# A change to a kernel

A Trainium2 kernel in raw Bass. Each change is traced through the code before it is run; then its result is given, and at the end why.

## The inputs

From the reference program:

~~~python
kernel_name = 'mk_decoder_postln_d1_seqx_r4_4b4b1f'
~~~

The reference program's inputs, by name, type and shape:

~~~text
x: float32 [4, 512, 512]
ctx_1024: float32 [4, 512, 256]
L0_attn_Wq: float32 [512, 512]
L0_attn_Wk: float32 [512, 512]
L0_attn_Wv: float32 [512, 512]
L0_attn_Wo: float32 [512, 512]
L0_xattn_Wq: float32 [128, 256]
L0_xattn_bq: float32 [128]
L0_xattn_Wk: float32 [128, 256]
L0_xattn_bk: float32 [128]
L0_ffn_gate_w: float32 [8, 512]
L0_ffn_W: float32 [512, 512]
L0_ffn_atoms: float32 [64, 4096]
L0_ffn_expert_atom_weights: float32 [8, 64]
L0_ffn_importance: float32 [8, 4096]
L0_ffn_mask_idx: int32 [4096]
~~~

## The kernel

This version passes the check below. Parts that the changes do not touch are left out, as marked.

~~~python
from contextlib import ExitStack
import concourse.bass as bass
from concourse import mybir
P = 128
B, T, D = 4, 512, 512
# ... lines 6 to 13 stand in the diff
COLS = T + T - P
SLOTS = 8
C, DX = 256, 128
CC = C // P
E, ATOMS, NS = 8, 64, 4096
CHUNKS = NS // P
EG = 4
TOK = B * T
TT = TOK // P
J = 2 * TOK // P + E - 1
ZERO_COLS, ZERO_REP = 256, 16
ZERO_DMAS = D * D * E // (P * ZERO_COLS * ZERO_REP)
# ... lines 26 to 33 left out
AX = mybir.AxisListType
Q_PART = (0, 0, 0, 1, 1, 2)
K_PART = (0, 1, 2, 0, 1, 0)
NP_ = len(Q_PART)
ROWS = NP_ * DK
MROWS = ROWS + 3
class Common:
    def __init__(self, nc, ctx):
        sb = lambda name, shape, dt: ctx.enter_context(nc.sbuf_tensor(name, shape, dt))
# ... lines 43 to 96 stand in the diff
        place = at
        if step[0] in kinds:
            sharing = [n for n in range(at + 1, len(plan)) if plan[n][0] in kinds + others][:2]
            place = min(at + by, sharing[1] - 1 if len(sharing) == 2 else len(plan))
        out.append((place, at, step))
    return [step for *_, step in sorted(out)]
def attention(nc, c, x_t, wq_t, wk_t, wv_t, parts_dram, o_dram, idx_row, idx_col, atoms, eaw, imp_t, s_dram):
    plan = attention_plan()
    general = [s for s in plan if s[0] in ("proj_q", "proj_k", "proj_v", "max_t", "o_t", "entry_w", "entry_v", "entry_s")]
    bank_of = {s: (n % 2, n // 2) for n, s in enumerate(general)}
    s_order = {s: n for n, s in enumerate(s for s in plan if s[0] == "score_max")}
    vector_plan = later(plan, ("proj_q", "proj_k", "o_t", "entry_v", "entry_s"), ("proj_v", "max_t", "entry_w"), 4)
    p_order = {s: n for n, s in enumerate(s for s in plan if s[0] in ("proj_q", "proj_k"))}
    with ExitStack() as ctx:
        sb = lambda name, shape, dt: ctx.enter_context(nc.sbuf_tensor(name, shape, dt))
        sem = lambda name: ctx.enter_context(nc.semaphore(name))
        x_raw = sb("x_raw", [P, KC, T], F32)
        x_hi = sb("x_hi", [P, KC, T], F32R)
# ... lines 115 to 123 stand in the diff
        rest = sb("rest", [P, T], F32)
# ... lines 125 to 131 stand in the diff
        mask = sb("mask", [P, 2, P], BF16)
        mask_e = sb("mask_e", [P, 2, P], BF16)
        id_b = sb("id_b", [P, P], BF16)
        row_i = sb("row_i", [P, EG * P], I32)
        col_i, col_f = sb("col_i", [P, CHUNKS], I32), sb("col_f", [P, CHUNKS], F32)
        same = sb("same", [P, EG, P], F32)
        after = sb("after", [P, P], BF16)
        earlier = sb("earlier", [P, P], BF16)
        atom_sb = sb("atom_sb", [ATOMS, EG * P], F32)
        imp = sb("imp", [P, CHUNKS, E], F32)
        ew, ew_t = sb("ew", [E, ATOMS], F32), sb("ew_t", [ATOMS, E], F32)
        st = sb("st", [E, 4], F32)
        value = sb("value", [P, EG, E], F32)
        e_value = sb("e_value", [P, CHUNKS, E], F32)
        e_index = sb("e_index", [P, CHUNKS], I32)
        dup = sb("dup", [P, CHUNKS], F32)
        place_i, high_i = sb("place_i", [P, CHUNKS], I32), sb("high_i", [P, CHUNKS], I32)
        place, spare_i, spare = sb("place", [P, CHUNKS], F32), sb("spare_i", [P, CHUNKS], I32), sb("spare", [P, CHUNKS], F32)
        ps_g = [ctx.enter_context(nc.psum_tensor(f"ps_g{i}", [P, T], F32)) for i in range(2)]
        ps_s = [ctx.enter_context(nc.psum_tensor(f"ps_s{i}", [P, T], F32)) for i in range(2)]
        ps_e = [ctx.enter_context(nc.psum_tensor(f"ps_e{i}", [P, T], F32)) for i in range(3)]
        ps_o = ctx.enter_context(nc.psum_tensor("ps_o", [P, T], F32))
        w_loaded = [sem(f"w_loaded{i}") for i in range(3)]
        w_hi_done, w_lo_done = sem("w_hi_done"), sem("w_lo_done")
        x_loaded, x_hi_done, x_lo_done = sem("x_loaded"), sem("x_hi_done"), sem("x_lo_done")
        const_done, ones_done, fill_done, o_cleared = sem("const_done"), sem("ones_done"), sem("fill_done"), sem("o_cleared")
        g_full = [sem(f"g_full{i}") for i in range(2)]
# ... lines 159 to 166 stand in the diff
        pv_done, o_copied, den_done, norm_done = (
            sem("pv_done"), sem("o_copied"), sem("den_done"), sem("norm_done"))
        o_stored = [sem(f"o_stored{i}") for i in range(2)]
        eaw_in, imp_in, col_in, row_in, atoms_in = sem("eaw_in"), sem("imp_in"), sem("col_in"), sem("row_in"), sem("atoms_in")
        eaw_max, eaw_exp, imp_exp, soft_done = sem("eaw_max"), sem("eaw_exp"), sem("imp_exp"), sem("soft_done")
        entry_link, same_done, dup_done, entry_ready = sem("entry_link"), sem("same_done"), sem("dup_done"), sem("entry_ready")
        zeroed, entry_added = sem("zeroed"), sem("entry_added")
        block = ctx.enter_context(nc.Block())
        def wait_full(eng, step):
            bank, nth = bank_of[step]
            eng.wait_ge(g_full[bank], nth + 1)
            return ps_g[bank]
        def wait_free(eng, step):
            bank, nth = bank_of[step]
            eng.wait_ge(g_free[bank], nth + 1)
# ... lines 182 to 197 stand in the diff
                sp.dma_start(row_i[:], idx_row[g * EG * P:(g + 1) * EG * P].partition_broadcast(P)).then_inc(row_in, 16)
                if g:
                    wait_full(sp, ("entry_v", g - 1))
                sp.dma_start(atom_sb[:], atoms[:, g * EG * P:(g + 1) * EG * P]).then_inc(atoms_in, 16)
            for i, w in enumerate((wq_t, wk_t, wv_t)):
# ... lines 203 to 205 left out
            sp.dma_start(ew[:], eaw).then_inc(eaw_in, 16)
# ... lines 207 to 209 left out
            for step in plan:
                kind, r = step[:2]
                if kind == "split_x" and r + 1 < B:
                    sp.wait_ge(x_hi_done, r + 1)
                    sp.wait_ge(x_lo_done, r + 1)
                    sp.dma_start(x_raw[:], x_t[r + 1].rearrange("(k p) t -> p k t", p=P)).then_inc(x_loaded, 16)
# ... lines 216 to 231 stand in the diff
                        rows = D * D // ZERO_DMAS
                        for n in range(ZERO_DMAS):
                            sp.dma_start(s_dram[n * rows:(n + 1) * rows].rearrange("(p a b) e -> p a (b e)", p=P, a=ZERO_REP),
                                         c.zeros[:].unsqueeze(1).broadcast_to([P, ZERO_REP, ZERO_COLS])).then_inc(zeroed, 16)
# ... lines 236 to 246 stand in the diff
            sp.wait_ge(entry_added, 16 * CHUNKS)
        @block.gpsimd
        def _(pool):
            pool.memset(c.id_f[:], 0.0).then_inc(fill_done, 1)
# ... lines 251 to 254 left out
            pool.affine_select(out=c.id_f[:], in_=c.id_f[:], compare_op=ALU.not_equal, fill=1.0, base=0,
# ... lines 256 to 266 left out
            pool.wait_ge(const_done, 6)
            pool.memset(c.zeros[:], 0.0).then_inc(const_done, 1)
# ... lines 269 to 287 stand in the diff
                        pool.tensor_tensor(x_lo[:, k], x_raw[:, k], x_hi[:, k].bitcast(F32), ALU.subtract)
                    pool.drain().then_inc(x_lo_done, 1)
        @block.scalar
        def _(act):
# ... lines 292 to 296 left out
                    act.activation(x_hi[:], x_raw[:], ACT.Copy).then_inc(x_hi_done, 1)
            for step in plan:
# ... lines 299 to 305 stand in the diff
                    ps = wait_full(act, step)
                    if no >= 2:
                        act.wait_ge(part_stored[no % 2], 16 * (no // 2))
                    act.activation(parts[:, no % 2, 0], ps[:], ACT.Copy, scale=scale).then_inc(part1_done, 1)
                if kind == "proj_v":
# ... lines 311 to 319 stand in the diff
                    act.activation(imp[:], imp[:], ACT.Exp, scale=-1.0).then_inc(imp_exp, 1)
                if kind == "score_exp":
                    head = HR * r + step[2]
# ... lines 323 to 326 left out
                    for half, (c0, c1) in enumerate(((0, T), (T, COLS))):
                        e = 2 * head + half
                        act.wait_ge(e_full, e + 1)
                        act.activation(probs[:, head % SLOTS, c0:c1], ps_e[e % 3][:, 0:c1 - c0], ACT.Exp).then_inc(exp_done, 1)
                if kind == "pv":
                    g = GROUPS * r + step[2]
                    act.wait_ge(pv_done, g + 1)
                    if g >= 1:
                        wait_full(act, ("o_t", (g - 1) // GROUPS, (g - 1) % GROUPS))
                    act.activation(o_sb[:], ps_o[:], ACT.Copy).then_inc(o_copied, 1)
        @block.vector
        def _(dve):
# ... lines 339 to 343 left out
            dve.memset(ps_o[:], 0.0).then_inc(o_cleared, 1)
            dve.memset(k_st[ROWS:P], 1.0).then_inc(ones_done, 1)
            for i in range(3):
                dve.wait_ge(w_hi_done, i + 1)
                dve.tensor_tensor(w_lo[:, i], w_raw[:, i], w_hi[:, i].bitcast(F32), ALU.subtract).then_inc(w_lo_done, 1)
                if i == 0:
                    dve.wait_ge(x_hi_done, 1)
                    dve.tensor_tensor(x_lo[:], x_raw[:], x_hi[:].bitcast(F32), ALU.subtract).then_inc(x_lo_done, 1)
            for step in vector_plan:
                kind, r = step[:2]
                if kind in ("proj_q", "proj_k"):
                    no, scale = p_order[step], DK ** -0.5 if kind == "proj_q" else 1.0
                    slot = no % 2
                    ps = ps_g[bank_of[step][0]]
                    dve.wait_ge(part1_done, no + 1)
                    if no:
                        dve.wait_ge(part3_done, no)
                    dve.scalar_tensor_tensor(out=rest[:], in0=ps[:], scalar=scale, in1=parts[:, slot, 0],
                                             op0=ALU.mult, op1=ALU.subtract).then_inc(g_free[bank_of[step][0]], 1)
                    wait_free(dve, step)
                    dve.tensor_copy(parts[:, slot, 1], rest[:]).then_inc(part2_done, 1)
                    dve.wait_ge(part2_done, no + 1)
                    dve.tensor_tensor(parts[:, slot, 2], rest[:], parts[:, slot, 1], ALU.subtract).then_inc(part3_done, 1)
                if kind == "score_max":
                    s, (i, a) = s_order[step], step[2:]
                    per = 4 if i == 0 else 2
                    width = T // per
# ... lines 371 to 378 stand in the diff
                        h = per * a + n
# ... lines 380 to 386 stand in the diff
                    if r:
                        dve.wait_ge(m_stacked[(r - 1) % 2], 48 * ((r - 1) // 2 + 1))
                    n = TILES * HR
                    dve.tensor_copy(m_part[:, 0], ps[0:n, 0:P]).then_inc(m_step, 1)
                    dve.wait_ge(m_step, 4 * r + 1)
                    dve.tensor_tensor(m_rest[:], ps[0:n, 0:P], m_part[:, 0], ALU.subtract).then_inc(g_free[bank], 1)
                    wait_free(dve, step)
# ... lines 394 to 402 stand in the diff
                    dve.tensor_scalar(ew[:], ew[:], st[:, 2:3], None, ALU.mult).then_inc(soft_done, 1)
                    dve.wait_ge(imp_exp, 1)
                    link(dve.tensor_scalar(imp[:], imp[:], 1.0, None, ALU.add))
# ... lines 406 to 408 left out
                    link(dve.tensor_scalar(place_i[:], col_i[:], D - 1, D.bit_length() - 1, ALU.bitwise_and, ALU.logical_shift_left))
                    link(dve.tensor_scalar(high_i[:], col_i[:], D.bit_length() - 1, None, ALU.logical_shift_right))
                    link(dve.tensor_copy(place[:], high_i[:]))
                    link(dve.tensor_copy(spare[:], place_i[:]))
                    link(dve.tensor_tensor(place[:], place[:], spare[:], ALU.add))
                    link(dve.tensor_copy(spare[:], spare_i[:]))
                    link(dve.tensor_tensor(spare[:], spare[:], place[:], ALU.subtract))
                    ps = wait_full(dve, step)
                    dve.tensor_copy(ew_t[:], ps[0:ATOMS, 0:E]).then_inc(g_free[bank_of[step][0]], 1)
                if kind == "entry_v":
                    dve.wait_ge(row_in, 16 * (r + 1))
                    if r:
                        wait_full(dve, ("entry_s", r - 1))
                    dve.tensor_tensor(same[:], row_i[:].rearrange("p (c s) -> p c s", s=P),
                                      col_f[:, EG * r:EG * (r + 1)].unsqueeze(2).broadcast_to([P, EG, P]), ALU.is_equal).then_inc(same_done, 1)
                    ps = wait_full(dve, step)
                    dve.tensor_tensor(value[:].rearrange("p c e -> p (c e)"), ps[:, 0:EG * E],
                                      imp[:, EG * r:EG * (r + 1)].rearrange("p c e -> p (c e)"), ALU.mult).then_inc(g_free[bank_of[step][0]], 1)
                    dve.wait_ge(same_done, r + 1)
                    for n in range(EG):
                        if EG * r + n:
                            dve.wait_ge(dup_done, EG * r + n)
                        dve.tensor_tensor_reduce(out=earlier[:], in0=same[:, n], in1=after[:], scale=1.0, scalar=0.0, op0=ALU.mult,
                                                 op1=ALU.max, accum_out=dup[:, EG * r + n:EG * r + n + 1]).then_inc(dup_done, 1)
                if kind == "entry_s":
                    own = slice(EG * r, EG * (r + 1))
                    ps = wait_full(dve, step)
                    dve.tensor_copy(e_value[:, own].rearrange("p c e -> p (c e)"), ps[:, 0:EG * E]).then_inc(g_free[bank_of[step][0]], 1)
                    dve.wait_ge(dup_done, EG * (r + 1))
                    link(dve.tensor_tensor(dup[:, own], dup[:, own], spare[:, own], ALU.mult))
                    wait_free(dve, step)
                    dve.tensor_tensor(e_index[:, own], dup[:, own], place[:, own], ALU.add).then_inc(entry_ready, 1)
                if kind == "o_t":
# ... lines 442 to 444 left out
                    dve.reciprocal(r_den[:, g % 2], heads[:, :, :, DK]).then_inc(den_done, 1)
# ... lines 446 to 448 left out
                    for i in range(TILES):
                        last = dve.tensor_tensor(
                            o_n[:, r % 2, i, step[2] * 64:(step[2] + 1) * 64].rearrange("p (h d) -> p h d", h=4),
                            heads[:, i, :, 0:DK], r_den[:, g % 2, i].unsqueeze(2).broadcast_to([P, 4, DK]), ALU.mult)
                        if i == TILES - 1:
                            last.then_inc(norm_done, 1)
# ... lines 455 to 457 left out
        def _(pe):
# ... lines 459 to 464 left out
            for step in plan:
                kind, r = step[:2]
# ... lines 467 to 503 stand in the diff
                        pe.wait_ge(ones_done, 1)
                    if h == 0:
                        pe.wait_ge(m_stacked[r % 2], 48 * (r // 2 + 1))
                    for half in range(2):
                        e = 2 * (HR * r + h) + half
                        if e >= 3:
# ... lines 510 to 517 stand in the diff
                        if c1 == T:
                            right = right.unsqueeze(1).broadcast_to([P, 2, 2 * P])
                            mm = pe.matmul(ps_e[e % 3][:].rearrange("p (a w) -> p a w", a=2), id_b[:], right, start=False, stop=True, skip_group_check=True)
                        else:
                            for a0, width in ((0, 2 * P), (2 * P, P)):
                                mm = pe.matmul(ps_e[e % 3][:, a0:a0 + width], id_b[:], right[:, 0:width], start=False,
                                               stop=True, skip_group_check=True)
                        mm.then_inc(e_full, 1)
                if kind == "entry_w":
                    ps, full = take_bank(step)
                    pe.wait_ge(soft_done, 1)
                    pe.transpose(ps[0:ATOMS, 0:E], ew[:], c.id_f[0:E, 0:E]).then_inc(full, 1)
                if kind == "entry_v":
                    ps, full = take_bank(step)
                    pe.wait_ge(atoms_in, 16 * (r + 1))
                    if r == 0:
                        wait_free(pe, ("entry_w", 0))
                    for n in range(EG):
                        mm = pe.matmul(ps[:, n * E:(n + 1) * E], atom_sb[:, n * P:(n + 1) * P], ew_t[:], start=True, stop=True)
                    mm.then_inc(full, 1)
                if kind == "entry_s":
                    ps, full = take_bank(step)
                    pe.wait_ge(same_done, r + 1)
                    wait_free(pe, ("entry_v", r))
                    for n in range(EG):
                        mm = pe.matmul(ps[:, n * E:(n + 1) * E], same[:, n], value[:, n], start=True, stop=True)
                    mm.then_inc(full, 1)
                if kind == "pv":
                    g = GROUPS * r + step[2]
# ... lines 547 to 550 left out
                        pe.wait_ge(o_copied, g)
                    for j in range(TILES):
# ... lines 553 to 559 stand in the diff
                if kind == "o_t":
                    g = GROUPS * r + step[2]
                    ps, full = take_bank(step)
                    pe.wait_ge(o_copied, g + 1)
                    for i in range(TILES):
                        mm = pe.transpose(ps[:, i * P:(i + 1) * P], o_sb[:, i * P:(i + 1) * P], c.id_f[:])
                    mm.then_inc(full, 1)
def cross_plan():
    def maps(b):
        return [("qx", b), ("kx", b)] + rows("energy", b) + turned("a_t", b)
    def turned(kind, b):
        return [(kind, b, k) for k in range(KC)]
    def rows(kind, b):
        return [(kind, b, i) for i in range(TILES)]
    plan = maps(0) + turned("o_t", 0) + rows("o_proj", 0)
# ... lines 575 to 583 left out
def cross(nc, c, x, o_dram, ctx_t, wxq_t, wxk_t, bxq, bxk, wo_t, w_t, gate_t, x2_dram, base, logits):
    plan = cross_plan()
# ... lines 586 to 590 left out
    with ExitStack() as ctx:
        sb = lambda name, shape, dt: ctx.enter_context(nc.sbuf_tensor(name, shape, dt))
        sem = lambda name: ctx.enter_context(nc.semaphore(name))
# ... lines 594 to 614 left out
        ps = [ctx.enter_context(nc.psum_tensor(f"ps_c{i}", [P, T], F32)) for i in range(8)]
        wo_in, wf_in, wx_in, g_in = sem("wo_in"), sem("wf_in"), sem("wx_in"), sem("g_in")
        w_hi_done, w_lo_done, half_done = sem("cw_hi_done"), sem("cw_lo_done"), sem("half_done")
        full = [sem(f"c_full{i}") for i in range(8)]
# ... lines 619 to 633 left out
        for step in plan:
# ... lines 635 to 638 left out
        def _(sp):
# ... lines 640 to 644 left out
            sp.dma_start(on_sb[:, 0], o_dram[0].rearrange("(i p) f -> p i f", p=P)).then_inc(on_in[0], 16)
# ... lines 646 to 650 left out
            sp.dma_start(on_sb[:, 1], o_dram[1].rearrange("(i p) f -> p i f", p=P)).then_inc(on_in[1], 16)
            sp.dma_start(x_sb[:, 1], x[1].rearrange("(i p) f -> p i f", p=P)).then_inc(x_in[1], 16)
            for step in plan:
# ... lines 654 to 660 left out
                if kind == "o_proj" and step[2] == TILES - 1 and b + 2 < B:
                    sp.wait_ge(t_lo_done, KC * (turn_no[("o_t", b)] + 1))
                    sp.dma_start(on_sb[:, b % 2], o_dram[b + 2].rearrange("(i p) f -> p i f", p=P)).then_inc(on_in[b % 2], 16)
# ... lines 664 to 667 left out
            sp.wait_ge(x2_stored, 16 * B)
        @block.gpsimd
        def _(pool):
# ... lines 671 to 685 left out
        def _(act):
# ... lines 687 to 696 left out
            for step in plan:
# ... lines 698 to 709 left out
                if kind == "energy":
# ... lines 711 to 715 left out
                    act.activation(e_sb[:, i], ps[bank][:], ACT.Exp, bias=n_mx[:, i:i + 1],
                                   accum_out=a_sum[:, i:i + 1]).then_inc(free[bank], 1)
# ... lines 718 to 723 left out
                if kind in ("o_t", "x1_t", "x2_t"):
                    n, k = turn_no[step[:2]], step[2]
                    act.wait_ge(full[bank], nth + 1)
                    if n >= 2 and k == 0:
                        last = {"o_t": ("o_proj", TILES - 1), "x1_t": ("mix", TILES - 1), "x2_t": ("x2_w", TILES - 1)}
                        name, at = last[turns[n - 2][0]]
# ... lines 730 to 739 left out
        def _(dve):
# ... lines 741 to 804 left out
        def _(pe):
# ... lines 806 to 818 left out
            for n, step in enumerate(plan):
# ... lines 820 to 825 left out
                if kind in ("qx", "kx"):
# ... lines 827 to 829 left out
                    for m, (s, t, k) in enumerate((s, t, k) for s, t in three for k in range(CC)):
                        mm = pe.matmul(out[:], (wx_hi, wx_lo)[s][:, w, k], (c_hi, c_lo)[t][:, k], start=m == 0, stop=m == 3 * CC - 1)
# ... lines 832 to 866 left out
                if kind == "logit_t":
                    lb, _ = bank_of[("logit", b)]
                    pe.wait_ge(free[lb], frees[("logit", b)])
                    for i in range(TILES):
                        mm = pe.transpose(out[:, i * P:(i + 1) * P], lg_sb[:, i * P:(i + 1) * P], c.id_f[:])
                mm.then_inc(full[bank], 1)
def experts(nc, c, s_dram, x2_dram, y_dram, base, logits, out):
    with ExitStack() as ctx:
        sb = lambda name, shape, dt: ctx.enter_context(nc.sbuf_tensor(name, shape, dt))
        sem = lambda name: ctx.enter_context(nc.semaphore(name))
        XG, Y, HALF = 4, 3, D // 2
# ... lines 878 to 886 left out
        before, ones = sb("before", [P, P], F32), sb("ones", [P, P], F32)
# ... lines 888 to 905 left out
        ps = [ctx.enter_context(nc.psum_tensor(f"ps_x{i}", [P, T], F32)) for i in range(8)]
        PS_T, PS_Y = ps[0:3], ps[3:6]
# ... lines 908 to 922 left out
        def _(sp):
            for k in range(2 * KC):
# ... lines 925 to 927 left out
                rows = s_dram[(k // 2) * P * D:(k // 2 + 1) * P * D].rearrange("(p r) e -> p (r e)", p=P)
# ... lines 929 to 938 left out
        def _(pool):
# ... lines 940 to 952 left out
            for j in range(J):
                if j >= XG:
                    pool.wait_ge(t_full, j - XG + 1)
                pool.indirect_dma_start(out=xg[:, j % XG], out_offset=None, in_=x2_dram,
                                        in_offset=bass.IndirectOffsetOnAxis(ap=pair_token[:, j:j + 1], axis=0)
# ... lines 958 to 960 left out
            for i in range(TT):
                for n in range(2):
                    if i:
                        pool.wait_ge(added, 2 * (i - 1) + n + 1)
                    pool.indirect_dma_start(out=yg[:, n], out_offset=None, in_=y_dram,
                                            in_offset=bass.IndirectOffsetOnAxis(ap=slot_i[:, n, i:i + 1], axis=0)
# ... lines 967 to 971 left out
        def _(act):
# ... lines 973 to 995 left out
        def _(dve):
# ... lines 997 to 1070 left out
            for i in range(TT):
# ... lines 1072 to 1074 left out
                for m in range(2):
                    dve.wait_ge(y_gathered[m], 16 * (i + 1))
                    dve.scalar_tensor_tensor(out=slot, in0=yg[:, m], scalar=w_top[:, m, i:i + 1], in1=base[:, i] if m == 0 else slot,
                                             op0=ALU.mult, op1=ALU.add).then_inc(added, 1)
# ... lines 1079 to 1083 left out
                dve.tensor_scalar(var_e[:, i:i + 1], mv[:, i, 1:2], EPS, None, ALU.add).then_inc(var_done, 1)
# ... lines 1085 to 1088 left out
        def _(pe):
# ... lines 1090 to 1097 left out
            def turn(j):
# ... lines 1099 to 1101 left out
                for k in range(KC):
                    mm = pe.transpose(PS_T[j % 3][:, k * P:(k + 1) * P], xg[:, j % XG, k * P:(k + 1) * P], c.id_f[:])
                mm.then_inc(t_full, 1)
            turn(0)
            pe.wait_ge(s_lo_done, 2 * KC)
            for j in range(J):
# ... lines 1108 to 1114 left out
                for m, (s, u, k) in enumerate(terms):
                    right = (s_hi, s_lo)[u][:, k, bass.ds(expert, 1), :].rearrange("p o n -> p (o n)")
                    mm = pe.matmul(PS_Y[j % 3][:], (l_hi, l_lo)[s][:, j % 2, k * P:(k + 1) * P], right,
                                   start=m == 0, stop=m == len(terms) - 1)
                mm.then_inc(y_full, 1)
def decoder_layer(nc, a, out):
    dram = lambda name, shape, dt: nc.dram_tensor(name, shape, dt, kind="Internal").ap()
    parts_dram = dram("parts_dram", [2, ROUNDS, 3, FR, T], BF16)
    o_dram = dram("o_dram", [B, T, D], F32)
    s_dram = dram("s_dram", [D * D + NS, E], F32)
    x2_dram = dram("x2_dram", [TOK, D], F32)
    y_dram = dram("y_dram", [J * P, D], F32)
    with ExitStack() as ctx:
        c = Common(nc, ctx)
        attention(nc, c, a["x_t"], a["wq_t"], a["wk_t"], a["wv_t"], parts_dram, o_dram,
                  a["idx_row"], a["idx_col"], a["atoms"], a["expert_atom_weights"], a["importance_t"], s_dram)
        base = ctx.enter_context(nc.sbuf_tensor("base", [P, TT, D], F32))
        logits = ctx.enter_context(nc.sbuf_tensor("logits", [P, TT, E], F32))
        cross(nc, c, a["x"], o_dram, a["ctx_t"], a["wxq_t"], a["wxk_t"], a["bxq"], a["bxk"], a["wo_t"], a["w_t"],
              a["gate_t"], x2_dram, base, logits)
        experts(nc, c, s_dram, x2_dram, y_dram, base, logits, out)
def kernel(x, ctx_1024, L0_attn_Wq, L0_attn_Wk, L0_attn_Wv, L0_attn_Wo, L0_xattn_Wq, L0_xattn_bq, L0_xattn_Wk,
           L0_xattn_bk, L0_ffn_gate_w, L0_ffn_W, L0_ffn_atoms, L0_ffn_expert_atom_weights, L0_ffn_importance,
           L0_ffn_mask_idx):
    import numpy as np
    import concourse.bacc as bacc
# ... lines 1141 to 1147 stand in the diff
        "wxq_t": lay(n(L0_xattn_Wq).T), "wxk_t": lay(n(L0_xattn_Wk).T),
        "bxq": lay(n(L0_xattn_bq).reshape(DX, 1)), "bxk": lay(n(L0_xattn_bk).reshape(DX, 1)),
        "gate_t": lay(n(L0_ffn_gate_w).T), "w_t": lay(n(L0_ffn_W).T), "atoms": lay(n(L0_ffn_atoms)),
        "expert_atom_weights": lay(n(L0_ffn_expert_atom_weights)),
        "importance_t": lay(n(L0_ffn_importance).reshape(E, CHUNKS, P).transpose(2, 1, 0).reshape(P, CHUNKS * E)),
        "idx_row": lay(n(L0_ffn_mask_idx)), "idx_col": lay(n(L0_ffn_mask_idx).reshape(CHUNKS, P).T),
# ... lines 1154 to 1156 left out
    out = nc.dram_tensor("out", [TOK, D], F32, kind="ExternalOutput").ap()
    decoder_layer(nc, a, out)
    r = run_bass_kernel_spmd(nc, [{f"in_{k}": v for k, v in arrays.items()}], core_ids=[0])
    return r.results[0]["out"].reshape(B, T, D)
~~~

## The check

Each version is built for the chip and then run in the instruction-level simulator with its race detector on. The run must end, and the outputs must be finite and agree with the reference within bounds. A version can fail by a data race, a semaphore race, a deadlock, NaN or inf, wrong values, a read of memory that it has not written, or a refusal by the build. The simulator fills memory that was never written with NaN and refuses most reads of bytes that still belong to an earlier tile. The race detector takes semaphore waits and drains, with what follows from them, as order. Queue order serves between TensorE's matmuls and transposes, except in the row-tile case below; on another engine it does not order a compute instruction's write after an earlier compute instruction's read, whatever the distance. It also counts as data races, when nothing orders them, two engines on one PSUM bank and 32-partition quadrant, reads included; two matmuls from different row tiles of one tiling mode into one bank and quadrant; and two Pool instructions in which different Q7 cores both read or both write the same 16 partitions, the cores being counted from each operand's start partition. A wait on an engine's compute instruction covers its earlier compute instructions. Most reads of SBUF or PSUM bytes last written under another tensor's name are refused, padding included.

## Change 1, to the kernel above

~~~diff
--- before.py
+++ after.py
@@ -6,8 +6,10 @@
 HEADS, DK = 32, 16
 KC = D // P
 TILES = T // P
-ROUNDS = 2 * B
-HR = HEADS // 2
+PER_BATCH = 4
+ROUNDS = PER_BATCH * B
+HR = HEADS // PER_BATCH
+STACKS = 4
 FR = HR * DK
 GROUPS = HR // 4
 BLOCKS = 2 * TILES - 1
@@ -43,54 +45,25 @@
         self.id_f = sb("id_f", [P, P], F32)
         self.zeros = sb("zeros", [P, ZERO_COLS], F32)
 def attention_plan():
-    s_items = [(0, a) for a in range(HR // 4)] + [(i, a) for i in range(1, TILES) for a in range(HR // 2)]
-    def project(kinds, r):
-        return [(k, r, n) for k in kinds for n in range(TILES if k == "proj_v" else 2)]
-    def spread(steps, among):
-        out, done = [], 0
-        for n, item in enumerate(among):
-            out.append(item)
-            until = len(steps) * (n + 1) // len(among)
-            out += steps[done:until]
-            done = until
-        return out
-    plan = [("split_x", 0)] + project(("proj_q", "proj_k", "proj_v"), 0) + project(("proj_q",), 1)
-    plan += spread(project(("proj_k", "proj_v"), 1), [("score_max", 0, *s) for s in s_items])
-    plan.append(("max_t", 0))
-    groups = 0
+    at = []
     for r in range(ROUNDS):
-        ahead = []
-        if r + 2 < ROUNDS:
-            ahead = project(("proj_q", "proj_k"), r + 2)
-            if r % 2 == 0:
-                plan.append(("split_x", r // 2 + 1))
-        if r == 0:
-            ahead.insert(1, ("entry_w", 0))
-        for n in range(2 if 1 <= r <= CHUNKS // EG // 2 else 0):
-            ahead.insert(3 * n + 1, ("entry_v", groups))
-            ahead.insert(3 * n + 3, ("entry_s", groups))
-            groups += 1
-        put = 0
-        maxima, done = ([("score_max", r + 1, *s) for s in s_items] if r + 1 < ROUNDS else []), 0
-        first, last = 4, HR - 2
-        start = 3 if r % 2 == 0 else 0
-        for n in range(HR):
-            plan.append(("score_exp", r, n))
-            until = len(maxima) * min(max(n + 1 - first, 0), last - first) // (last - first)
-            plan += maxima[done:until]
-            done = until
-            until = len(ahead) * max(n + 1 - start, 0) // (HR - start)
-            plan += ahead[put:until]
-            put = until
-            if n >= 5 and n % 4 == 1:
-                plan.append(("pv", r, n // 4 - 1))
-            if n >= 7 and n % 4 == 3:
-                plan.append(("o_t", r, n // 4 - 1))
-            if n == HR - 2 and r + 1 < ROUNDS:
-                plan.append(("max_t", r + 1))
-        tail = project(("proj_v",), r + 2) if r + 2 < ROUNDS else []
-        plan += tail[0:0] + [("pv", r, GROUPS - 1)] + tail[0:1] + [("o_t", r, GROUPS - 1)] + tail[1:]
-    return plan
+        t = HR * r
+        at += [(t + n, "score_exp", r, n) for n in range(HR)]
+        s_items = [(0, a) for a in range(HR // 4)] + [(i, a) for i in range(1, TILES) for a in range(HR // 2)]
+        at += [(t - HR - 3 + HR * k / len(s_items), "score_max", r, *s) for k, s in enumerate(s_items)]
+        at.append((t - 2.5, "max_t", r))
+        at += [(t - 18.2, "proj_q", r), (t - 16.2, "proj_k", r)]
+        if r % 2 == 0:
+            at += [(t - 10.4 + n, "proj_v", r, n) for n in range(TILES)]
+        if r % PER_BATCH == 0:
+            at.append((t - 21.8, "split_x", r // PER_BATCH))
+        for g in range(GROUPS):
+            at += [(t + 4 * g + 5.6, "pv", r, g), (t + 4 * g + 7.3, "o_t", r, g)]
+    at += [(19.1, "entry_in", 0), (21.1, "entry_w", 0)]
+    for g in range(CHUNKS // EG):
+        at += [(24.3 + 5 * g, "entry_v", g), (26.7 + 5 * g, "entry_s", g)]
+        at += [(31.3 + 5 * g + n, "scatter", EG * g + n) for n in range(EG)]
+    return [tuple(step) for _, *step in sorted(at, key=lambda s: s[0])]
 def later(plan, kinds, others, by):
     out = []
     for at, step in enumerate(plan):
@@ -115,9 +88,9 @@
         x_lo = sb("x_lo", [P, KC, T], F32R)
         w_hi = sb("w_hi", [P, 3, KC, D], F32R)
         w_lo = sb("w_lo", [P, 3, KC, D], F32R)
-        q_st = sb("q_st", [P, 2, HR, T], BF16)
-        k_st = sb("k_st", [P, 2, HR, T], BF16)
-        v_sb = sb("v_sb", [P, 2, TILES, HR, DK + 1], F32)
+        q_st = sb("q_st", [P, STACKS, HR, T], BF16)
+        k_st = sb("k_st", [P, STACKS, HR, T], BF16)
+        v_sb = sb("v_sb", [P, 2, TILES, 2 * HR, DK + 1], F32)
         probs = sb("probs", [P, SLOTS, COLS], F32)
         w_raw = probs[:, 0:7, :].rearrange("p s c -> p (s c)")[:, 0:3 * KC * D].rearrange("p (w k n) -> p w k n", w=3, k=KC)
         parts = sb("parts", [P, 2, 3, T], BF16)
@@ -125,7 +98,7 @@
         o_sb = sb("o_sb", [P, T], F32)
         o_n = sb("o_n", [P, 2, TILES, FR], F32)
         r_den = sb("r_den", [P, 2, TILES, 4], F32)
-        n_max = sb("n_max", [P, HR, TILES], F32)
+        n_max = sb("n_max", [P, 2, HR, TILES], F32)
         masked = sb("masked", [P, 2, T], BF16)
         m_rest = sb("m_rest", [TILES * HR, P], F32)
         m_part = sb("m_part", [TILES * HR, 3, P], BF16)
@@ -159,8 +132,8 @@
         g_free = [sem(f"g_free{i}") for i in range(2)]
         part1_done, rest_done, part2_done, part3_done = sem("part1_done"), sem("rest_done"), sem("part2_done"), sem("part3_done")
         part_stored = [sem(f"part_stored{i}") for i in range(2)]
-        q_stacked = [sem(f"q_stacked{i}") for i in range(2)]
-        k_stacked = [sem(f"k_stacked{i}") for i in range(2)]
+        q_stacked = [sem(f"q_stacked{i}") for i in range(STACKS)]
+        k_stacked = [sem(f"k_stacked{i}") for i in range(STACKS)]
         m_stacked = [sem(f"m_stacked{i}") for i in range(2)]
         s_full, s_max_done = sem("s_full"), sem("s_max_done")
         m_step, e_full, exp_done = sem("m_step"), sem("e_full"), sem("exp_done")
@@ -182,16 +155,16 @@
         @block.sync
         def _(sp):
             def load_stacks(r):
-                if r >= 2:
-                    sp.wait_ge(e_full, 2 * HR * (r - 1))
+                if r >= STACKS:
+                    sp.wait_ge(e_full, 2 * HR * (r - STACKS + 1))
                 for i in range(2):
-                    sp.wait_ge(part_stored[i], 16 * 2 * (r + 1))
+                    sp.wait_ge(part_stored[i], 16 * (r + 1))
                 for src, repeat, first in ((0, 3, 0), (1, 2, 3), (2, 1, 5)):
                     rows = slice(first * DK, (first + repeat) * DK)
-                    sp.dma_start(k_st[rows, r % 2], parts_dram[1, r, 0:repeat].rearrange("a (d h) t -> (a d) h t", d=DK)
-                                 ).then_inc(k_stacked[r % 2], 16)
-                    sp.dma_start(q_st[rows, r % 2], parts_dram[0, r, src].rearrange("(d h) t -> d h t", d=DK).unsqueeze(0)
-                                 .broadcast_to([repeat, DK, HR, T])).then_inc(q_stacked[r % 2], 16)
+                    sp.dma_start(k_st[rows, r % STACKS], parts_dram[1, r, 0:repeat].rearrange("a (d h) t -> (a d) h t", d=DK)
+                                 ).then_inc(k_stacked[r % STACKS], 16)
+                    sp.dma_start(q_st[rows, r % STACKS], parts_dram[0, r, src].rearrange("(d h) t -> d h t", d=DK).unsqueeze(0)
+                                 .broadcast_to([repeat, DK, HR, T])).then_inc(q_stacked[r % STACKS], 16)
             def load_entries(g):
                 if g:
                     sp.wait_ge(same_done, g)
@@ -216,16 +189,14 @@
                 if kind in ("proj_q", "proj_k"):
                     no, which = p_order[step], int(kind == "proj_k")
                     sp.wait_ge(part3_done, no + 1)
-                    sp.dma_start(parts_dram[which, r, :, step[2] * P:(step[2] + 1) * P].rearrange("a p t -> p a t"),
-                                 parts[:, no % 2]).then_inc(part_stored[no % 2], 16)
-                    if r < 2 and which and step[2]:
+                    sp.dma_start(parts_dram[which, r].rearrange("a p t -> p a t"), parts[:, no % 2]).then_inc(part_stored[no % 2], 16)
+                    if which:
                         load_stacks(r)
                 if kind == "max_t":
                     sp.wait_ge(m_step, 4 * (r + 1))
-                    if r >= 2:
-                        sp.wait_ge(e_full, 2 * HR * (r - 1))
+                    sp.wait_ge(q_stacked[r % STACKS], 16 * 3 * (r // STACKS + 1))
                     for n in range(3):
-                        sp.dma_start(q_st[ROWS + n:ROWS + n + 1, r % 2].rearrange("o h (i t) -> o (h i) t", i=TILES),
+                        sp.dma_start(q_st[ROWS + n:ROWS + n + 1, r % STACKS].rearrange("o h (i t) -> o (h i) t", i=TILES),
                                      m_part[:, n]
                                      ).then_inc(m_stacked[r % 2], 16)
                     if r == 0:
@@ -236,11 +207,9 @@
                         sp.dma_start(s_dram[D * D:].rearrange("(p b) e -> p (b e)", p=P), c.zeros[:, 0:CHUNKS * E]).then_inc(zeroed, 16)
                 if kind == "entry_v" and r + 1 < CHUNKS // EG:
                     load_entries(r + 1)
-                if kind == "pv" and step[2] == GROUPS - 1 and r + 2 < ROUNDS:
-                    load_stacks(r + 2)
                 if kind == "o_t" and step[2] == GROUPS - 1:
                     sp.wait_ge(norm_done, GROUPS * (r + 1))
-                    sp.dma_start(o_dram[r // 2, :, (r % 2) * FR:(r % 2 + 1) * FR].rearrange("(i p) f -> p i f", p=P),
+                    sp.dma_start(o_dram[r // PER_BATCH, :, (r % PER_BATCH) * FR:(r % PER_BATCH + 1) * FR].rearrange("(i p) f -> p i f", p=P),
                                  o_n[:, r % 2]).then_inc(o_stored[r % 2], 16)
             for i in range(2):
                 sp.wait_ge(o_stored[i], 16 * ROUNDS // 2)
@@ -269,19 +238,16 @@
             pool.iota(spare_i[:], pattern=[[P, CHUNKS]], base=D * D, channel_multiplier=1).then_inc(const_done, 1)
             pool.memset(v_sb[:, :, :, :, DK:DK + 1], 1.0).then_inc(const_done, 1)
             pool.tensor_copy(id_b[:], c.id_f[:]).then_inc(const_done, 1)
-            chunk = 0
             for step in plan:
                 kind, r = step[:2]
-                if kind == "score_exp":
-                    if r >= 2 and chunk < CHUNKS and step[2] % 2:
-                        if chunk == 0:
-                            pool.wait_ge(zeroed, 16 * (ZERO_DMAS + 1))
-                        else:
-                            pool.wait_ge(entry_added, 16 * chunk)
-                        pool.wait_ge(entry_ready, chunk // EG + 1)
-                        pool.indirect_dma_start(out=s_dram, out_offset=bass.IndirectOffsetOnAxis(ap=e_index[:, chunk:chunk + 1], axis=0),
-                                                in_=e_value[:, chunk], in_offset=None, compute_op=ALU.add).then_inc(entry_added, 16)
-                        chunk += 1
+                if kind == "scatter":
+                    if r == 0:
+                        pool.wait_ge(zeroed, 16 * (ZERO_DMAS + 1))
+                    else:
+                        pool.wait_ge(entry_added, 16 * r)
+                    pool.wait_ge(entry_ready, r // EG + 1)
+                    pool.indirect_dma_start(out=s_dram, out_offset=bass.IndirectOffsetOnAxis(ap=e_index[:, r:r + 1], axis=0),
+                                            in_=e_value[:, r], in_offset=None, compute_op=ALU.add).then_inc(entry_added, 16)
                 if kind == "split_x" and r:
                     pool.wait_ge(x_hi_done, r + 1)
                     for k in range(KC):
@@ -299,7 +265,7 @@
                 kind, r = step[:2]
                 if kind == "split_x" and r:
                     act.wait_ge(x_loaded, 16 * (r + 1))
-                    wait_full(act, ("proj_v", 2 * r - 1, TILES - 1))
+                    wait_full(act, ("proj_v", PER_BATCH * r - 2, TILES - 1))
                     act.activation(x_hi[:], x_raw[:], ACT.Copy).then_inc(x_hi_done, 1)
                 if kind in ("proj_q", "proj_k"):
                     no, scale = p_order[step], DK ** -0.5 if kind == "proj_q" else 1.0
@@ -311,9 +277,9 @@
                     ps = wait_full(act, step)
                     if r == 0 and step[2] == 0:
                         act.wait_ge(const_done, 10)
-                    act.activation(v_sb[:, r % 2, step[2], :, 0:DK], ps[:, 0:FR].rearrange("p (h d) -> p h d", d=DK),
+                    act.activation(v_sb[:, r // 2 % 2, step[2], :, 0:DK], ps[:, 0:2 * FR].rearrange("p (h d) -> p h d", d=DK),
                                    ACT.Copy).then_inc(g_free[bank_of[step][0]], 1)
-                if kind == "max_t" and r == 0:
+                if kind == "entry_in":
                     act.wait_ge(eaw_max, 1)
                     act.activation(ew[:], ew[:], ACT.Exp, bias=st[:, 0:1], accum_out=st[:, 1:2]).then_inc(eaw_exp, 1)
                     act.wait_ge(imp_in, 16)
@@ -371,8 +337,8 @@
                     if s == 0:
                         dve.wait_ge(const_done, 10)
                     dve.wait_ge(s_full, s + 1)
-                    if s and (i, a) == (0, 0):
-                        wait_full(dve, ("max_t", r - 1))
+                    if r >= 2 and (i, a) == (0, 0):
+                        wait_full(dve, ("max_t", r - 2))
                     if s >= 2:
                         dve.wait_ge(s_max_done, s - 1)
                     for n in range(per):
@@ -380,7 +346,7 @@
                         last = dve.tensor_tensor_reduce(
                             out=masked[:, s % 2, n * width:(n + 1) * width], in0=ps_s[s % 2][:, n * width:(n + 1) * width],
                             in1=mask[:].rearrange("p w k -> p (w k)")[:, 2 * P - width:], scale=-1.0, scalar=-NEG,
-                            op0=ALU.add, op1=ALU.min, accum_out=n_max[:, h, i:i + 1])
+                            op0=ALU.add, op1=ALU.min, accum_out=n_max[:, r % 2, h, i:i + 1])
                     last.then_inc(s_max_done, 1)
                 if kind == "max_t":
                     ps, (bank, nth) = wait_full(dve, step), bank_of[step]
@@ -394,9 +360,9 @@
                     dve.tensor_copy(m_part[:, 1], m_rest[:]).then_inc(m_step, 1)
                     dve.wait_ge(m_step, 4 * r + 2)
                     dve.tensor_tensor(m_part[:, 2], m_rest[:], m_part[:, 1], ALU.subtract).then_inc(m_step, 2)
-                    if r == 0:
-                        dve.wait_ge(eaw_in, 16)
-                        dve.tensor_reduce(st[:, 0:1], ew[:], AX.X, ALU.max, negate=True).then_inc(eaw_max, 1)
+                if kind == "entry_in":
+                    dve.wait_ge(eaw_in, 16)
+                    dve.tensor_reduce(st[:, 0:1], ew[:], AX.X, ALU.max, negate=True).then_inc(eaw_max, 1)
                 if kind == "entry_w":
                     dve.wait_ge(eaw_exp, 1)
                     link(dve.reciprocal(st[:, 2:3], st[:, 1:2]))
@@ -467,37 +433,36 @@
                 if kind in ("proj_q", "proj_k", "proj_v"):
                     w = ("proj_q", "proj_k", "proj_v").index(kind)
                     pe.wait_ge(w_lo_done, w + 1)
-                    pe.wait_ge(x_lo_done, r // 2 + 1)
+                    pe.wait_ge(x_lo_done, r // PER_BATCH + 1)
                     ps, full = take_bank(step)
                     terms = [(a, b, k) for a, b in ((0, 0), (0, 1), (1, 0)) for k in range(KC)]
                     for n, (a, b, k) in enumerate(terms):
                         wt, xt = (w_hi, w_lo)[a], (x_hi, x_lo)[b]
-                        f0 = (r % 2) * FR
+                        f0 = (r % PER_BATCH) * FR
                         if kind == "proj_v":
-                            mm = pe.matmul(ps[:, 0:FR], xt[:, k, step[2] * P:(step[2] + 1) * P], wt[:, w, k, f0:f0 + FR],
+                            mm = pe.matmul(ps[:, 0:2 * FR], xt[:, k, step[2] * P:(step[2] + 1) * P], wt[:, w, k, f0:f0 + 2 * FR],
                                            start=n == 0, stop=n == len(terms) - 1)
                         else:
-                            f0 += step[2] * P
                             mm = pe.matmul(ps[:], wt[:, w, k, f0:f0 + P], xt[:, k], start=n == 0, stop=n == len(terms) - 1)
                     mm.then_inc(full, 1)
                 if kind == "score_max":
                     s, (i, a) = s_order[step], step[2:]
                     if (i, a) == (0, 0):
-                        pe.wait_ge(q_stacked[r % 2], 16 * 3 * (r // 2 + 1))
-                        pe.wait_ge(k_stacked[r % 2], 16 * 3 * (r // 2 + 1))
+                        pe.wait_ge(q_stacked[r % STACKS], 16 * 3 * (r // STACKS + 1))
+                        pe.wait_ge(k_stacked[r % STACKS], 16 * 3 * (r // STACKS + 1))
                     if s >= 2:
                         pe.wait_ge(s_max_done, s - 1)
                     ps, per = ps_s[s % 2], 4 if i == 0 else 2
                     width = T // per
                     for n in range(per):
                         h = per * a + n
-                        mm = pe.matmul(ps[:, n * width:(n + 1) * width], q_st[0:ROWS, r % 2, h, i * P:(i + 1) * P],
-                                       k_st[0:ROWS, r % 2, h, (i + 1) * P - width:(i + 1) * P], start=True, stop=True)
+                        mm = pe.matmul(ps[:, n * width:(n + 1) * width], q_st[0:ROWS, r % STACKS, h, i * P:(i + 1) * P],
+                                       k_st[0:ROWS, r % STACKS, h, (i + 1) * P - width:(i + 1) * P], start=True, stop=True)
                     mm.then_inc(s_full, 1)
                 if kind == "max_t":
                     ps, full = take_bank(step)
                     pe.wait_ge(s_max_done, (r + 1) * len(s_order) // ROUNDS)
-                    pe.transpose(ps[0:TILES * HR, 0:P], n_max[:].rearrange("p h i -> p (h i)"), c.id_f[:]).then_inc(full, 1)
+                    pe.transpose(ps[0:TILES * HR, 0:P], n_max[:, r % 2].rearrange("p h i -> p (h i)"), c.id_f[:]).then_inc(full, 1)
                 if kind == "score_exp":
                     h = step[2]
                     if r == 0 and h == 0:
@@ -510,8 +475,8 @@
                             pe.wait_ge(exp_done, e - 2)
                         for j in (2 * half, 2 * half + 1):
                             c0, width = 2 * P * (j % 2), min(2 * P, T - j * P)
-                            mm = pe.matmul(ps_e[e % 3][:, c0:c0 + width], k_st[0:MROWS, r % 2, h, j * P:(j + 1) * P],
-                                           q_st[0:MROWS, r % 2, h, j * P:j * P + width], start=j % 2 == 0, stop=False,
+                            mm = pe.matmul(ps_e[e % 3][:, c0:c0 + width], k_st[0:MROWS, r % STACKS, h, j * P:(j + 1) * P],
+                                           q_st[0:MROWS, r % STACKS, h, j * P:j * P + width], start=j % 2 == 0, stop=False,
                                            skip_group_check=True)
                         c1 = c0 + width
                         right = mask_e[:].rearrange("p w q -> p (w q)")
@@ -553,7 +518,7 @@
                         width = min(2 * P, T - j * P)
                         for n in range(4):
                             h = 4 * step[2] + n
-                            mm = pe.matmul(ps_o[32 * n:32 * n + DK + 1, j * P:j * P + width], v_sb[:, r % 2, j, h],
+                            mm = pe.matmul(ps_o[32 * n:32 * n + DK + 1, j * P:j * P + width], v_sb[:, r // 2 % 2, j, r % 2 * HR + h],
                                            probs[:, (HR * r + h) % SLOTS, 2 * P * j:2 * P * j + width],
                                            start=j == 0, stop=True, skip_group_check=True)
                     mm.then_inc(pv_done, 1)
@@ -1141,7 +1106,7 @@
     from concourse.bass_utils import run_bass_kernel_spmd
     lay = np.ascontiguousarray
     n = lambda v: np.asarray(v)
-    by_element = lambda w: lay(n(w).T.reshape(D, 2, HR, DK).transpose(0, 1, 3, 2).reshape(D, D))
+    by_element = lambda w: lay(n(w).T.reshape(D, PER_BATCH, HR, DK).transpose(0, 1, 3, 2).reshape(D, D))
     arrays = {
         "x": lay(n(x)), "x_t": lay(n(x).transpose(0, 2, 1)), "ctx_t": lay(n(ctx_1024).transpose(0, 2, 1)),
         "wq_t": by_element(L0_attn_Wq), "wk_t": by_element(L0_attn_Wk), "wv_t": lay(n(L0_attn_Wv).T), "wo_t": lay(n(L0_attn_Wo).T),
~~~

### Trace

1. The diff, hunk by hunk.
- Constants: `PER_BATCH = 4`, so ROUNDS 8 to 16, HR 16 to 8, FR 256 to 128, GROUPS 4 to 2; `STACKS = 4`.
- `attention_plan`: steps now sorted by a time. One proj_q and one proj_k per round, four proj_v per two rounds, new kinds `entry_in` and `scatter`.
- Buffers: `q_st`, `k_st` with 4 stacks; `v_sb` holds 2*HR heads; `n_max` has 2 slots.
- Semaphores: `q_stacked`, `k_stacked` become four each.
- SP: `load_stacks` after each proj_k; the max_t store waits on `q_stacked`; the load at the last pv is gone; `o_dram` columns by quarter.
- Pool: scatter driven by plan steps. ACT: split_x wait, `v_sb` index, `entry_in`.
- DVE: `n_max` slot, wait on max_t r-2, `entry_in`.
- PE: projection columns, stacks, `n_max` slot, pv's `v_sb` index.
- Host: `by_element` splits into four.

2. Space and shapes. `q_st` was 2*16*512*2 = 32768 bytes per partition and is now 4*8*512*2 = 32768. `v_sb` is 2*4*16*17*4 both ways. `n_max` is 256 bytes both ways; `o_n`, `m_rest` and `m_part` do not grow. The transpose takes n_max[:, r % 2] as [128, 32] into ps[0:32, 0:128], matching `n = TILES * HR` = 32. No space or operand problem appears.

3. Does the head numbering survive? `by_element` orders the columns (part, d, h) with h = 8, and f0 = (r % 4)*128, so the row is d*8+h; `"(d h) t -> d h t"` with d = 16 undoes it. proj_v at even r takes 256 columns from 0 or 256, which is 16 heads; pv reads `r % 2 * HR + h`. For r = 3 that gives `v_sb` slot 1, heads 8 to 15, thus heads 24 to 31. The o_dram columns 384 to 511 agree.

4. Buffer reuse. `k_st`/`q_st` stack r % 4: SP waits `e_full` 2*8*(r-3), which is all of round r-4; at r = 4 that is 16, the whole of round 0. The max row is written after that wait in SP's own stream. `v_sb`: proj_v(4) stands at 32-10.4 = 21.6, while pv(1, 1) stands at 8+9.6 = 17.6, where ACT waits `pv_done`; ACT writes slot 0 afterwards. `n_max`: the first score_max of r waits for max_t r-2 to be full. These uses are ordered.

5. Semaphore counts. p_order gives proj_q(r) = 2r and proj_k(r) = 2r+1, so each `part_stored[i]` stands at 16*(r+1) after round r, which is the value `load_stacks` awaits. s_order has 14 steps per round (2 + 3*4), 224 in all, so max_t waits (r+1)*14. `o_stored` ends at 128 = 8*16. Counts match.

6. Entry steps. entry_in at 19.1 has DVE raise `eaw_max`, ACT then raises `eaw_exp` and `imp_exp`, and entry_w at 21.1 consumes them. `scatter` 0 at 31.3 follows entry_s 0 at 26.7; the 32 chunks run in order, each behind `entry_added`. `zeroed` is raised at max_t 0. Nothing circular shows here.

7. Now the head of the new plan, by hand. Round 0 has t = 0, round 1 has t = 8.
- index 0: split_x 0, at -21.8
- index 1: proj_q 0, at -18.2
- index 2: proj_k 0, at -16.2
- index 3: score_max (0, 0, 0), at -11
- index 4: score_max (0, 0, 1), at -11+8/14 = -10.43
- index 5: proj_v (0, 0), at -10.4
- index 6: proj_q 1, at -10.2
Round 2's earliest entry is -2.2 and round 4's split_x is 10.2, so nothing else comes in between. In the old plan all of round 0's projections and more stood before the first score_max.

8. DVE does not walk `plan`; it walks `vector_plan = later(plan, ("proj_q", "proj_k", "o_t", ...), (...), 4)`. Does the delay move a projection past the first score_max? `place = min(at + by, sharing[1] - 1 ...)`:
- proj_q 0: at = 1, the sharing steps are indices 2 and 5, so place = min(5, 4) = 4.
- proj_k 0: at = 2, sharing 5 and 6, so place = min(6, 5) = 5.
- score_max at index 3 is in neither tuple's delayed set, so place = 3.
Sorted: split_x, score_max (0,0,0), proj_q 0, score_max (0,0,1), proj_k 0, proj_v. DVE meets a score_max before either projection. The clamp only protects the bank order of `ps_g`; it takes no account of score_max's dependence on the projections.

9. Can DVE pass that score_max? After `const_done` it executes `dve.wait_ge(s_full, s + 1)` with s = 0. `s_full` is raised only by PE's score_max. PE has filled bank 0 with proj_q 0 and bank 1 with proj_k 0 (both first uses), then at (i, a) == (0, 0) executes `pe.wait_ge(q_stacked[r % STACKS], 16 * 3 * (r // STACKS + 1))`, that is `q_stacked[0]` >= 48, and the same for `k_stacked[0]`.

10. Who raises `q_stacked[0]`? Only `load_stacks(0)` on SP, called at proj_k 0. Before that, SP at proj_q 0 executes `sp.wait_ge(part3_done, no + 1)` with no = 0. `part3_done` is raised only in DVE's proj_q/proj_k branch, which stands behind the blocked score_max. ACT can finish `part1_done`, but that does not reach `part3_done`. DVE's work before its loop holds only w_lo, x_lo and memsets.

11. The cycle is DVE (`s_full` >= 1), PE (`q_stacked[0]` >= 48), SP (`part3_done` >= 1), DVE. All three values are still 0 and no other printed line increments them. Queues run in program order, so no timing gets round it. The left-out lines cannot move DVE's order, since the loop is `for step in vector_plan` and both branches' waits are printed.

12. Remaining place: in steady state the same delay is harmless. proj_k(r) is at t-16.2 and its score_max at t-11, with many score_exp and score_max entries of other rounds between, so four entries do not span it. Only the sparse start, with no entry between -16.2 and -11, lets the delay cross.

13. Weighing: numbering, reuse, counts and space close. The one fault is a wait cycle at DVE's first score_max, certain on every schedule and met before any output is produced. The forecast is a deadlock in which SP, PE and DVE, with ACT and the Pool behind them, stop in attention's first round.

Verdict before the run: it deadlocks (chance of passing: 3 in 100).

### Result

The version deadlocked.

~~~text
DeadlockException: Deadlock detected!
simulate(): machine quiescent with 21 timeline(s) still parked — deadlock:
  core 0 I-1552: parked on SemWait { wait: SyncWait { sync_type: semaphore, id: 132, ant_name: Some("s_full"), wait_mode: sem_ge_imm, wait_value: Some(1), wait_reg: None }, receive_overhead_ns: 7 }
  core 0 I-3419: parked on SemWait { wait: SyncWait { sync_type: semaphore, id: 122, ant_name: Some("q_stacked0"), wait_mode: sem_ge_imm, wait_value: Some(48), wait_reg: None }, receive_overhead_ns: 12 }
  core 0 I-451: parked on SemWait { wait: SyncWait { sync_type: semaphore, id: 106, ant_name: Some("x_hi_done"), wait_mode: sem_ge_imm, wait_value: Some(2), wait_reg: None }, receive_overhead_ns: 35 }
[cut]
~~~

## Trying a fix

Steps 8 to 11 found it: I-1552 is DVE waiting `s_full` for 1, I-3419 PE waiting `q_stacked0` for 48; I-451 waits behind them for `x_hi_done` 2. The message is cut. `later` must hold each projection before its own round's first `score_max`.

~~~diff
--- before.py
+++ after.py
@@ -72,4 +72,6 @@
             sharing = [n for n in range(at + 1, len(plan)) if plan[n][0] in kinds + others][:2]
             place = min(at + by, sharing[1] - 1 if len(sharing) == 2 else len(plan))
+            if step[0] in ("proj_q", "proj_k"):
+                place = min(place, next(n for n in range(at + 1, len(plan)) if plan[n][:2] == ("score_max", step[1])))
         out.append((place, at, step))
     return [step for *_, step in sorted(out)]
~~~

Both round 0 projections now get place 3; their smaller `at` sorts them before the `score_max` at index 3. DVE then raises `part3_done`, and SP can fill stack 0. Later rounds have far more than four entries before their maxima, so bank order stays as it was. Space and counts do not change. The risk is a race or wait hidden by the early stop, perhaps in left-out waits; the printed reuse and entry steps appear ordered. Chance of passing: 77 in 100.

The patched version passed the check.

The pass confirms that the wait cycle is gone and that no second fault was hidden behind it in the simulator; the patched version was not run on a chip. The patch cures the fault: DVE now reaches `part3_done` before it needs `s_full`. It gives up only the delay of round 0's two projections, which the clamp had already cut from four places to three. The forecast's worry about left-out waits was a guess, and nothing came of it. No other place needs mending.

## Why change 1 failed

The deciding rule is in the code: each engine takes its steps in order, so a delayed producer must not cross a step of its own queue whose wait depends on it through other engines. Before the change, all of round 0's projections, and proj_q of round 1, stood ahead of the first score_max. The Trainium skill's page on debugging hangs lists unsatisfiable semaphore waits as a cause, so a chip would hang too (not run).

The trace in hindsight. Steps 8 to 11 decided it, and their places, 4 and 5 against 3, hold.

Step 6 is false in "each behind `entry_added`": scatter 0 waits for `zeroed` to reach `16 * (ZERO_DMAS + 1)`, and only scatters 1 to 31 wait on `entry_added`. This does not touch the fault.

Step 10's "holds only w_lo, x_lo and memsets" rests partly on left-out DVE lines; the parked `s_full` wait bears out that DVE got past them and no further than its first score_max. Step 12's claim that the delay is harmless in later rounds was not settled by the deadlock. The patched version's pass bears it out: from round 1 on, the first maxima stand more than four entries after the projections, so the added bound changes nothing there.

To carry over. When a plan is reordered or thinned and one engine walks a copy shifted by list positions, recompute that copy's first entries and check that no shifted producer has crossed a step whose wait depends on it through other engines.
